# A change to a kernel

A Trainium2 kernel in Tile for eight cores. Each change is traced through the code before it is run; then its result is given, and at the end why.

## The inputs

From the reference program:

~~~python
kernel_name = 'mk_xattn_ffn_d1_seqx_r4_3e3110'
~~~

The reference program's inputs, by name, type and shape, before any split over the cores:

~~~text
x: bfloat16 [1, 2048, 256]
ctx_1024: bfloat16 [1, 1601, 256]
L0_xattn_Wq: bfloat16 [256, 256]
L0_xattn_bq: bfloat16 [256]
L0_xattn_Wk: bfloat16 [256, 256]
L0_xattn_bk: bfloat16 [256]
L0_xattn_Wv: bfloat16 [256, 256]
L0_xattn_bv: bfloat16 [256]
L0_xattn_Wo: bfloat16 [256, 256]
L0_xattn_bo: bfloat16 [256]
L0_ffn_W_in: bfloat16 [256, 1024]
L0_ffn_b_in: bfloat16 [1024]
L0_ffn_W_out: bfloat16 [1024, 256]
L0_ffn_b_out: bfloat16 [256]
~~~

## The kernel

This version passes the check below.

~~~python
import numpy as np
import ml_dtypes
from concourse import bass, bass_isa, library_config, mybir
from concourse.libnrt import PhysicalAddress
from concourse.replica_groups import get_dma_mask_from_physical, logical_to_physical_core_id
F32 = mybir.dt.float32
F32R = mybir.dt.float32r
BF = mybir.dt.bfloat16
ALU = mybir.AluOpType
ACT = mybir.ActivationFunctionType
AX = mybir.AxisListType
I16 = mybir.dt.int16
L=2048
def slot_freqs(s):
    if s:
        return [(s+128*k,kind,2.0) for k in range(16) for kind in (0,1)]
    o=[(128*k,0,1.0 if k in(0,8) else 2.0) for k in range(9)]+[(128*k,1,2.0) for k in range(1,8)]
    return o+[(64+128*k,kind,2.0) for k in range(8) for kind in (0,1)]
def make_tables():
    t1=np.arange(128); t2=np.arange(16)
    F1=np.zeros((128,128)); F1inv=np.zeros((128,128))
    for s in range(64):
        if s==0:
            F1[:,0]=1; F1[:,1]=(-1.0)**t1
            F1inv[0]=1; F1inv[1]=(-1.0)**t1
        else:
            F1[:,2*s]=np.cos(2*np.pi*s*t1/128); F1[:,2*s+1]=-np.sin(2*np.pi*s*t1/128)
            F1inv[2*s]=np.cos(2*np.pi*s*t1/128); F1inv[2*s+1]=-np.sin(2*np.pi*s*t1/128)
    G=np.zeros((8,128,2,2,128))
    TA=np.zeros((8,128,2,2,16))
    CT=np.zeros((8,128,2,2,128))
    AB=np.zeros((8,128,2,2,2,16))
    G1=np.zeros((8,128,2,2,8,8)); G2=np.zeros((8,128,2,2,8,8))
    tau1=np.arange(16); tau2=np.arange(128)
    for r in range(8):
        for g in range(2):
            for sl in range(4):
                s=8*r+4*g+sl
                for i,(f,kind,c) in enumerate(slot_freqs(s)):
                    p=32*sl+i
                    w=2*np.pi*f/L
                    for R in range(8):
                        for tp in range(2):
                            th=w*(2*R+tp)
                            k0=16*R+8*g+2*sl
                            if s==0:
                                comp=0 if f%128==0 else 1
                                G[r,k0+comp,g,tp,p]=np.cos(th) if kind==0 else -np.sin(th)
                            elif kind==0:
                                G[r,k0,g,tp,p]=np.cos(th); G[r,k0+1,g,tp,p]=np.sin(th)
                            else:
                                G[r,k0,g,tp,p]=-np.sin(th); G[r,k0+1,g,tp,p]=np.cos(th)
                    CT[r,p,g,0]=np.cos(w*tau2); CT[r,p,g,1]=np.sin(w*tau2)
                    C=np.cos(128*w*tau1); S=np.sin(128*w*tau1)
                    cc=c/L/256
                    if kind==0:
                        TA[r,p,g,0]=cc*C; TA[r,p,g,1]=-cc*S
                    else:
                        sg=1.0 if f<1024 else -1.0
                        TA[r,p,g,0]=sg*cc*S; TA[r,p,g,1]=sg*cc*C
                    AB[r,p,g,0,0]=C; AB[r,p,g,0,1]=-S
                    AB[r,p,g,1,0]=S; AB[r,p,g,1,1]=C
                    for R in range(8):
                        for lp in range(2):
                            th=w*(2*R+lp); ct,st=np.cos(th)*c/L,np.sin(th)*c/L
                            re1,re2=(ct,-st) if kind==0 else (-st,-ct)
                            im1,im2=(st,ct) if kind==0 else (ct,-st)
                            if s==0:
                                comp=0 if f%128==0 else 1
                                G1[r,p,g,lp,R,2*sl+comp]=re1; G2[r,p,g,lp,R,2*sl+comp]=re2
                            else:
                                G1[r,p,g,lp,R,2*sl]=re1; G2[r,p,g,lp,R,2*sl]=re2
                                G1[r,p,g,lp,R,2*sl+1]=im1; G2[r,p,g,lp,R,2*sl+1]=im2
    return F1,F1inv,G,TA,CT,AB,G1,G2
def r11(a):
    u = np.ascontiguousarray(np.asarray(a, np.float32)).view(np.uint32)
    u = (u + np.uint32(0x7FF) + ((u >> np.uint32(12)) & np.uint32(1))) & np.uint32(0xFFFFF000)
    return u.view(np.float32)
def input_shard_spec():
    return {
        "L0_ffn_W_in": (None, ("core_a", "core_b", "hbm")),
        "L0_ffn_W_out": (("core_a", "core_b", "hbm"), None),
    }
def kernel(tc, ins, outs):
    nc = tc.nc
    F1, F1inv, G, TA, CT, ABT, G1, G2 = make_tables()
    bf = lambda a: np.ascontiguousarray(a, dtype=np.float32).astype(ml_dtypes.bfloat16)
    c_f1 = nc.inline_tensor(r11(F1), name="c_f1")
    sel = np.tile(np.eye(16, dtype=np.float32), (8, 1))
    c_id = nc.inline_tensor(np.concatenate([np.eye(128, dtype=np.float32), sel], 1), name="c_id")
    F1invp = F1inv.reshape(8, 2, 8, 128).transpose(1, 0, 2, 3).reshape(128, 128)
    rows = np.zeros((8, 3, 128), np.float32)
    rows[0, 0] = F1[100]
    rows[:, 1:] = F1[:100].sum(0)
    rows[0, 1] += F1[100]
    c_f1k = nc.inline_tensor(
        r11(np.concatenate([np.tile(F1[:100], (8, 1, 1)), rows[:, :1]], 1)), name="c_f1k"
    )
    hi = bf(rows.reshape(8, 384))
    lo = bf(rows.reshape(8, 384) - hi.astype(np.float32))
    c_row = nc.inline_tensor(np.stack([hi, lo], 1), name="c_row")
    Gv = G.reshape(8, 8, 2, 8, 2, 2, 128)
    Gn = np.stack([Gv[:, :, g, :, g] for g in range(2)], 0)
    Gn = Gn.transpose(1, 4, 2, 3, 0, 5).reshape(8, 128, 256)
    c_g = nc.inline_tensor(r11(Gn), name="c_g")
    c_pf = nc.inline_tensor(
        np.concatenate(
            [r11(CT.reshape(8, 128, 512)), TA.reshape(8, 128, 64)], 2
        ).astype(np.float32),
        name="c_pf",
    )
    WC = CT.transpose(0, 4, 2, 3, 1).reshape(8, 128, 512)
    abt_bits = np.ascontiguousarray(ABT.reshape(8, 128, 128), dtype=np.float32).view(ml_dtypes.bfloat16)
    c_pb = nc.inline_tensor(
        np.concatenate(
            [
                bf(np.concatenate([WC, G1.reshape(8, 128, 256), G2.reshape(8, 128, 256)], 2)),
                np.tile(bf(F1invp), (8, 1, 1)), abt_bits,
            ],
            2,
        ).view(np.float32),
        name="c_pb",
    )
    x, ctx, out = ins["x"], ins["ctx_1024"], outs[0]
    w = lambda n: ins["L0_xattn_" + n]
    ff = lambda n: ins["L0_ffn_" + n]
    with (
        tc.sbuf_pool(name="sb", bufs=1) as sb,
        tc.psum_pool(name="psw", bufs=1) as psw,
    ):
        T = lambda shape, dt, name: sb.tile(shape, dt, name=name)
        xt = T([128, 2, 256], BF, "xt")
        ct = T([128, 2, 256], BF, "ct")
        f1 = T([128, 128], F32R, "f1")
        g_r = T([128, 2, 128], F32R, "g_r")
        pf = T([128, 576], F32R, "pf")
        pb = T([128, 1408], BF, "pb")
        cid = T([128, 144], F32, "cid")
        wq = T([128, 2, 256], BF, "wq")
        wk = T([128, 2, 256], BF, "wk")
        wv = T([128, 2, 256], BF, "wv")
        wo = T([128, 2, 256], BF, "wo")
        wi = T([128, 2, 128], BF, "wi")
        wu = T([128, 256], BF, "wu")
        f1k = T([101, 128], F32R, "f1k")
        prow = T([128, 3, 128], BF, "prow")
        brow = T([128, 3, 256], BF, "brow")
        binr = T([8, 128], BF, "binr")
        bo_b = T([128, 256], BF, "bo_b")
        bout_b = T([128, 256], BF, "bout_b")
        dk = T([128, 2, 256], F32R, "dk")
        dq = T([128, 2, 256], F32R, "dq")
        dv = T([128, 2, 258], BF, "dv")
        dw = T([128, 8, 512], BF, "dw")
        dc = T([128, 128], F32, "dc")
        da = T([128, 2, 258], BF, "da")
        dm1 = T([128, 8], F32, "dm1")
        dm2 = T([128, 64], F32, "dm2")
        do = T([128, 8, 2, 256], BF, "do")
        ident, sel16 = cid[:, 0:128], cid[:, 128:144]
        ct_r = pf[:, 0:512].rearrange("p (g x t) -> p g x t", g=2, x=2)
        ta = pf[:, 512:576].bitcast(F32).rearrange("p (g f) -> p g f", g=2)
        f1inv = pb[:, 1024:1152]
        abt = pb[:, 1152:1408].bitcast(F32).rearrange("p (g a f) -> p g a f", g=2, a=2)
        wc = pb[:, 0:512].rearrange("t (g x p) -> t g x p", g=2, x=2)
        g1 = pb[:, 512:768].rearrange("p (g f) -> p g f", g=2)
        g2 = pb[:, 768:1024].rearrange("p (g f) -> p g f", g=2)
        eps = T([128, 1], F32, "eps")
        scr = T([128, 8], F32, "scr")
        orow = T([128, 128], BF, "orow")
        ones_f = T([128, 128], F32, "ones_f")
        q15 = T([128, 64], F32, "q15")
        heat = T([128, 512], BF, "heat")
        nc.vector.memset(eps[:], 1e-5)
        nc.vector.memset(heat[:], 0.0)
        nc.vector.memset(brow[:], 0.0)
        nc.vector.memset(prow[:], 0.0)
        nc.vector.memset(orow[:], 0.0)
        nc.vector.memset(orow[0:1, 0:1], 128.0)
        with tc.manual_schedule(), tc.collective(
            replica_groups=[list(range(8))],
            shared_outs=[dk[:], dq[:], dv[:], dw[:], dc[:], da[:], dm1[:], dm2[:], do[:]],
            sems=12,
        ) as cc:
            sems = iter(list(cc.sems))
            sent = []
            def send(dst, src, more=False, **kw):
                sem = sent[0][0] if sent else next(sems)
                sent.append((sem, cc.remote_dma_broadcast_einops(dst, src, remote_sem=sem, **kw), dst))
                if not more:
                    cc.wait_inc(sem, sum(s[1] for s in sent), acquire=[s[2] for s in sent])
                    sent.clear()
            E1 = dict(rearrange="R (S g p) c -> S (R p) g c", sizes={"g": 2, "p": 8})
            V, A, PE, PO = nc.vector, nc.scalar, nc.tensor, nc.gpsimd
            mm = PE.matmul
            def warm(n):
                for _ in range(n):
                    mm(p_heat[:], lhsT=heat[:, 0:128], rhs=heat[:], start=True, stop=True)
            wld = lambda n: w(n).rearrange("(k p) c -> p k c", p=128)
            xv = x.rearrange("o (p s) c -> p (o s c)", s=16)
            cv = ctx[0, 0:1600, :].rearrange("(p s) c -> p (s c)", s=16)
            nc.scalar.dma_start(out=f1[:].bitcast(F32), in_=c_f1[:, :])
            nc.scalar.dma_start(out=ct[100:101, 0, :], in_=ctx[0, 1600:1601, :])
            A.activation(scr[:, 0:1], eps[:], ACT.Sqrt)
            for arm in tc.SwitchCoreId([mybir.EngineType.SP], n=128):
                r = arm.logical % 8
                nc.sync.dma_start(
                    out=xt[:].rearrange("p a c -> p (a c)"), in_=xv[:, r * 512 : r * 512 + 512]
                )
                nc.sync.dma_start(
                    out=ct[0:100, :, :].rearrange("p a c -> p (a c)"), in_=cv[:, r * 512 : r * 512 + 512]
                )
                nc.sync.dma_start(out=f1k[:].bitcast(F32), in_=c_f1k[r, :, :])
                nc.sync.dma_start(out=wk[:], in_=wld("Wk"))
                nc.sync.dma_start(out=prow[0:2, :, :].rearrange("o a f -> o (a f)"), in_=c_row[r, :, :])
                nc.sync.dma_start(out=wq[:], in_=wld("Wq"))
                nc.sync.dma_start(out=pf[:].bitcast(F32), in_=c_pf[r, :, :])
                nc.sync.dma_start(out=g_r[:].rearrange("p g f -> p (g f)").bitcast(F32), in_=c_g[r, :, :])
            nc.sync.dma_start(out=cid[:], in_=c_id[:, :])
            nc.sync.dma_start(out=wv[:], in_=wld("Wv"))
            nc.sync.dma_start(out=wo[:], in_=wld("Wo"))
            nc.sync.dma_start(out=wu[:], in_=ff("W_out")[:, :])
            pid = nc.sync.partition_id()
            dyn = lambda t: t[bass.ds(pid, 1), :, :].rearrange("o p f -> (o p) f")
            for i, n in ((1, "bk"), (0, "bq")):
                PO.dma_start(out=brow[0:2, i, :], in_=w(n)[:].partition_broadcast(2))
            PO.dma_start(out=brow[0:2, 2, :], in_=w("bv")[:].partition_broadcast(2))
            V.memset(ones_f[:], 1.0)
            V.memset(q15[:], 1.0 / 32767.0)
            p_heat = psw.tile([128, 512], F32, name="p_heat")
            warm(8)
            st = T([128, 2, 6], F32, "st")
            mv = T([128, 2, 2], F32, "mv")
            sd = T([128, 2], F32, "sd")
            rs = T([128, 2], F32, "rs")
            h = [T([128, 256], F32R, f"h{t}") for t in range(2)]
            ctr = [T([101 - t, 256], F32R, f"ctr{t}") for t in range(2)]
            wkr = T([128, 2, 256], F32R, "wkr")
            wqr = T([128, 2, 256], F32R, "wqr")
            cfr = [T([128, 2, 128], F32R, f"cfr{t}") for t in range(2)]
            uk = [T([128, 256], F32R, f"uk{t}") for t in range(2)]
            hfr = [T([128, 2, 128], F32R, f"hfr{t}") for t in range(2)]
            uq = [T([128, 256], F32R, f"uq{t}") for t in range(2)]
            cfb = T([128, 2, 2, 128], BF, "cfb")
            gb = T([128, 2, 128], BF, "gb")
            idb = T([128, 128], BF, "idb")
            idr = T([128, 128], F32R, "idr")
            woc = T([128, 2, 258], BF, "woc")
            def root(tp):
                A.activation(sd[:, tp : tp + 1], mv[:, tp, 1:2], ACT.Sqrt, bias=eps[:], scale=1.0)
            def norm(tp):
                V.tensor_scalar(
                    out=h[tp][:], in0=xt[:, tp, :], scalar1=mv[:, tp, 0:1], scalar2=rs[:, tp : tp + 1],
                    op0=ALU.subtract, op1=ALU.mult,
                )
            PO.tensor_copy(wkr[:], wk[:])
            PO.tensor_copy(wqr[:], wq[:])
            PO.memset(woc[:, :, 256:258], 0.0)
            V.bn_stats(st[:, 0, :], xt[:, 0, :])
            V.bn_aggr(mv[:, 0, :], st[:, 0, :])
            root(0)
            A.copy(ctr[0][:], ct[0:101, 0, :])
            V.bn_stats(st[:, 1, :], xt[:, 1, :])
            V.reciprocal(rs[:, 0:1], sd[:, 0:1])
            V.bn_aggr(mv[:, 1, :], st[:, 1, :])
            root(1)
            A.copy(ctr[1][:], ct[0:100, 1, :])
            norm(0)
            V.reciprocal(rs[:, 1:2], sd[:, 1:2])
            norm(1)
            with tc.psum_pool(name="ps1", bufs=1) as ps1:
                PP = lambda shape, name: ps1.tile(shape, F32, name=name)
                p_uk = [PP([128, 256], f"p_uk{t}") for t in range(2)]
                p_uq = [PP([128, 256], f"p_uq{t}") for t in range(2)]
                p_cf = [PP([128, 2, 128], f"p_cf{t}") for t in range(2)]
                p_hf0 = PP([128, 2, 128], "p_hf0")
                p_hf = [p_hf0, p_cf[0]]
                def dft_x(tp):
                    for dh in range(2):
                        mm(
                            p_hf[tp][:, dh, :], lhsT=h[tp][:, dh * 128 : dh * 128 + 128], rhs=f1[:],
                            start=True, stop=True,
                        )
                    V.tensor_copy(hfr[tp][:], p_hf[tp][:])
                def dft_c(tp):
                    for dh in range(2):
                        mm(
                            p_cf[tp][:, dh, :], lhsT=ctr[tp][:, dh * 128 : dh * 128 + 128],
                            rhs=(f1k[:], f1[0:100, :])[tp], start=True, stop=True,
                        )
                    A.copy(cfr[tp][:], p_cf[tp][:])
                def project(p, tp, src, wr, dst, cp):
                    for dh in range(2):
                        mm(p[tp][:], lhsT=src[tp][:, dh, :], rhs=wr[:, dh, :], start=False, stop=dh == 1)
                    cp(dst[tp][:], p[tp][:])
                def sendkq(d, u, tp):
                    send(d[64 * tp : 64 * tp + 64], u[tp][:], more=tp == 0, **E1)
                def bias_q(tp):
                    mm(p_uq[tp][:], lhsT=orow[:], rhs=brow[:, 0, :], start=True, stop=False)
                def bias_k(tp):
                    mm(p_uk[tp][:], lhsT=prow[:, 1 + tp, :], rhs=brow[:, 1, :], start=True, stop=False)
                dft_c(0)
                dft_x(0)
                dft_c(1)
                bias_k(0)
                bias_k(1)
                project(p_uk, 0, cfr, wkr, uk, A.copy)
                sendkq(dk, uk, 0)
                dft_x(1)
                bias_q(0)
                project(p_uk, 1, cfr, wkr, uk, A.copy)
                sendkq(dk, uk, 1)
                project(p_uq, 0, hfr, wqr, uq, V.tensor_copy)
                sendkq(dq, uq, 0)
                bias_q(1)
                project(p_uq, 1, hfr, wqr, uq, A.copy)
                sendkq(dq, uq, 1)
                warm(1)
                for tp in range(2):
                    V.tensor_copy(cfb[:, :, tp, :], cfr[tp][:].bitcast(F32))
                PO.memset(wi[:, 0, 0:2], 0.0)
                nm = T([128, 2], F32, "nm")
                PO.memset(pb[:, 0:2], 0.0)
                PO.tensor_copy(idb[:], ident)
                PO.tensor_copy(gb[:], g_r[:].bitcast(F32))
                PO.tensor_copy(idr[:], ident)
                PO.tensor_scalar(out=nm[:], in0=mv[:, :, 0], scalar1=-1.0, scalar2=None, op0=ALU.mult)
                nc.sync.dma_start(out=wi[:], in_=ff("W_in").rearrange("(k p) c -> p k c", p=128))
                nc.sync.dma_start(out=pb[:].bitcast(F32), in_=dyn(c_pb))
                nc.sync.dma_start(out=binr[:], in_=ff("b_in").rearrange("(j p) -> j p", p=128))
                nc.sync.dma_start(out=bo_b[:], in_=w("bo")[:].partition_broadcast(128))
            with tc.psum_pool(name="ps", bufs=1) as ps:
                def P(shape, name, dt=F32, tag="A", bufs=5):
                    return ps.tile(shape, dt, name=name, tag=tag, bufs=bufs)
                wos = T([128, 2], F32, "wos")
                wom = T([128, 2], F32, "wom")
                vfb = T([128, 2, 256], BF, "vfb")
                wsrc = T([128, 256], BF, "wsrc")
                bcol = T([128, 8], F32, "bcol")
                wmine = T([128, 512], BF, "wmine")
                am = T([128, 2], F32, "am")
                sc = T([128, 2], F32, "sc")
                isc = T([128, 2], F32, "isc")
                wtmp = T([128, 2, 256], I16, "wtmp")
                wib = T([128, 256], BF, "wib")
                def scale_w(i, src):
                    V.tensor_reduce(out=am[:, i : i + 1], in_=src, axis=AX.X, op=ALU.max, apply_absolute_value=True)
                    V.tensor_scalar(
                        out=isc[:, i : i + 1], in0=am[:, i : i + 1], scalar1=1e-8, scalar2=1.0 / 127.0,
                        op0=ALU.max, op1=ALU.mult,
                    )
                    V.reciprocal(sc[:, i : i + 1], isc[:, i : i + 1])
                def quant_w(eng, i, src, dst):
                    eng.tensor_scalar(
                        out=wtmp[:, i, :], in0=src, scalar1=sc[:, i : i + 1], scalar2=None, op0=ALU.mult
                    )
                    eng.tensor_scalar(
                        out=dst, in0=wtmp[:, i, :], scalar1=isc[:, i : i + 1], scalar2=None, op0=ALU.mult
                    )
                scale_w(1, wu[:])
                V.reduce_sum(wos[:], wo[:], axis=AX.X)
                quant_w(PO, 1, wu[:], wmine[:, 256:512])
                PO.dma_start(out=bout_b[:], in_=ff("b_out")[:].partition_broadcast(128))
                zk = T([128, 2, 256], F32, "zk")
                pq = T([128, 2], F32, "pq")
                junk = T([128, 2, 256], F32, "junk")
                taq = T([128, 2, 32], F32R, "taq")
                p_vf = [P([128, 256], f"p_vf{ch}") for ch in range(2)]
                def values(ch):
                    for dh in range(2):
                        mm(
                            p_vf[ch][:], lhsT=wv[:, dh, ch * 128 : ch * 128 + 128],
                            rhs=cfb[:, dh].rearrange("p t f -> p (t f)"), start=dh == 0, stop=False,
                        )
                    mm(
                        p_vf[ch][:], lhsT=brow[:, 2, ch * 128 : ch * 128 + 128],
                        rhs=prow[:, 1:3, :].rearrange("p t f -> p (t f)"), start=False, stop=True,
                    )
                values(0)
                for g in range(2):
                    p = P([128, 256], f"p_zk{g}")
                    mm(p[:], lhsT=g_r[:, g, :], rhs=dk[:, g, :], start=True, stop=True)
                    A.copy(zk[:, g, :], p[:])
                values(1)
                A.copy(vfb[:, 0, :], p_vf[0][:])
                A.copy(vfb[:, 1, :], p_vf[1][:])
                p_zq = []
                for g in range(2):
                    p = P([128, 256], f"p_zq{g}")
                    mm(p[:], lhsT=g_r[:, g, :], rhs=dq[:, g, :], start=True, stop=True)
                    p_zq.append(p)
                warm(3)
                p_c = P([16, 128], "p_c", tag="S", bufs=2)
                for g in range(2):
                    V.tensor_tensor_reduce(
                        out=junk[:, g, :], in0=p_zq[g][:], in1=zk[:, g, :], scale=1.0, scalar=0.0,
                        op0=ALU.mult, op1=ALU.add, accum_out=pq[:, g : g + 1],
                    )
                    if g == 0:
                        A.activation(taq[:, g, :], ta[:, g, :], ACT.Copy, scale=pq[:, g : g + 1])
                    else:
                        V.tensor_scalar(
                            out=taq[:, g, :], in0=ta[:, g, :], scalar1=pq[:, g : g + 1], scalar2=None, op0=ALU.mult
                        )
                    for xx in range(2):
                        mm(
                            p_c[:], lhsT=taq[:, g, xx * 16 : xx * 16 + 16], rhs=ct_r[:, g, xx, :],
                            start=g == 0 and xx == 0, stop=g == 1 and xx == 1,
                        )
                p_wt = P([128, 256], "p_wt", dt=BF, tag="S", bufs=2)
                for k in range(2):
                    PE.transpose(p_wt[:, k * 128 : k * 128 + 128], wi[:, k, :], idb[:])
                V.tensor_scalar(out=wom[:], in0=wos[:], scalar1=1.0 / 256, scalar2=None, op0=ALU.mult)
                V.tensor_scalar(out=woc[:, :, 256], in0=wos[:], scalar1=1.0 / 256, scalar2=None, op0=ALU.mult)
                V.tensor_scalar(
                    out=woc[:, 0, 0:256], in0=wo[:, 0, :], scalar1=wom[:, 0:1], scalar2=None, op0=ALU.subtract
                )
                cpart = T([16, 128], F32, "cpart")
                A.copy(cpart[:], p_c[:])
                A.copy(wsrc[:], p_wt[:])
                send(dc[:], cpart[:], repeat="R p c -> S (R p) c")
                V.tensor_scalar(
                    out=woc[:, 1, 0:256], in0=wo[:, 1, :], scalar1=wom[:, 1:2], scalar2=None, op0=ALU.subtract
                )
                uv = [T([128, 258], BF, f"uv{t}") for t in range(2)]
                for tp in range(2):
                    p_uv = P([128, 258], f"p_uv{tp}")
                    for ch in range(2):
                        mm(
                            p_uv[:], lhsT=vfb[:, ch, tp * 128 : tp * 128 + 128], rhs=woc[:, ch, :],
                            start=ch == 0, stop=ch == 1,
                        )
                    A.copy(uv[tp][:], p_uv[:])
                    send(dv[64 * tp : 64 * tp + 64], uv[tp][:], more=True, **E1)
                send(dw[:, :, 256:512], wmine[:, 256:512], repeat="R p c -> S p R c")
                bom = T([128, 2], F32, "bom")
                boc = T([128, 256], F32, "boc")
                xc = T([128, 2, 258], F32R, "xc")
                A.activation(junk[:, 0, :], bo_b[:], ACT.Copy, scale=1.0 / 256, accum_out=bom[:, 0:1])
                A.mul(bom[:, 1:2], bom[:, 0:1], -1.0)
                scale_w(0, wsrc[:])
                V.tensor_scalar(out=wtmp[:, 0, :], in0=wsrc[:], scalar1=sc[:, 0:1], scalar2=None, op0=ALU.mult)
                A.activation(wib[:], wtmp[:, 0, :], ACT.Copy, scale=isc[:, 0:1])
                A.activation(boc[:], bo_b[:], ACT.Identity, bias=bom[:, 1:2], scale=1.0)
                warm(2)
                p_s = P([16, 128], "p_s", tag="S", bufs=2)
                mm(p_s[:], lhsT=sel16, rhs=dc[:], start=True, stop=True)
                m16 = T([16, 16], F32, "m16")
                wrk = T([16, 128], F32, "wrk")
                corr = T([16, 128], F32, "corr")
                mblk = T([16, 2, 16, 8], F32, "mblk")
                diag = cid[0:16, 0:16].unsqueeze(2).to_broadcast([16, 16, 8])
                warm(2)
                p_ca = P([128, 128], "p_ca")
                p_cb = P([128, 128], "p_cb")
                V.max(m16[:, 0:8], p_s[:])
                PO.tensor_tensor(
                    out=mblk[:, 0], in0=m16[:, 0:8].unsqueeze(1).to_broadcast([16, 16, 8]), in1=diag, op=ALU.mult
                )
                PO.memset(xc[:, :, 257:258].bitcast(F32), 0.0)
                PO.load_library(library_config._reserved_4)
                V.match_replace(wrk[:], m16[:, 0:8], p_s[:], -3.0e38)
                V.max(m16[:, 8:16], wrk[:])
                V.tensor_tensor(
                    out=mblk[:, 1], in0=m16[:, 8:16].unsqueeze(1).to_broadcast([16, 16, 8]), in1=diag, op=ALU.mult
                )
                A.copy(corr[:], p_s[:])
                A.activation(scr[0:16, 1:2], corr[0:16, 0:1], ACT.Exp, scale=0.0)
                zv = T([128, 2, 258], BF, "zv")
                p_zv = [P([128, 258], f"p_zv{g}") for g in range(2)]
                mm(p_ca[:], lhsT=ones_f[0:16, :], rhs=mblk[:, 0].rearrange("k a b -> k (a b)"), start=True, stop=True)
                p_ct = P([128, 16], "p_ct", tag="S", bufs=2)
                PE.transpose(p_ct[:], corr[:], ident[0:16, 0:16])
                mm(p_cb[:], lhsT=ones_f[0:16, :], rhs=mblk[:, 1].rearrange("k a b -> k (a b)"), start=True, stop=True)
                top = T([128, 16], F32, "top")
                wr2 = T([128, 256], F32, "wr2")
                nmax = T([128, 1], F32, "nmax")
                ex = T([128, 16], F32, "ex")
                V.max(top[:, 0:8], p_ca[:])
                V.match_replace(wr2[:, 0:128], top[:, 0:8], p_ca[:], -3.0e38)
                def residual(lp):
                    V.scalar_tensor_tensor(
                        out=xc[:, lp, 0:256], in0=xt[:, lp, :], scalar=nm[:, lp : lp + 1], in1=boc[:],
                        op0=ALU.add, op1=ALU.add,
                    )
                V.tensor_copy(wr2[:, 128:256], p_cb[:])
                V.tensor_scalar(out=nmax[:], in0=top[:, 0:1], scalar1=-1.0, scalar2=None, op0=ALU.mult)
                A.activation(ex[:], p_ct[:], ACT.Exp, bias=nmax[:], scale=1.0)
                p_wb = P([128, 256], "p_wb", dt=BF)
                for g in range(2):
                    mm(p_zv[g][:], lhsT=gb[:, g, :], rhs=dv[:, g, :], start=True, stop=True)
                for k in range(2):
                    PE.transpose(p_wb[:, k * 128 : k * 128 + 128], wib[:, k * 128 : k * 128 + 128], idb[:])
                p_bi = P([128, 8], "p_bi", dt=BF, tag="S", bufs=2)
                PE.transpose(p_bi[:], binr[:], idb[0:8, 0:8])
                A.copy(bcol[:], p_bi[:])
                for g in range(2):
                    A.copy(zv[:, g, :], p_zv[g][:])
                A.activation(xc[:, :, 256:257], mv[:, :, 0:1], ACT.Identity, bias=bom[:, 0:1], scale=1.0)
                A.copy(wmine[:, 0:256], p_wb[:])
                V.max(top[:, 8:16], wr2[:])
                wts = T([128, 16], BF, "wts")
                zrow = T([128, 1], F32, "zrow")
                V.scalar_tensor_tensor(
                    out=wts[:], in0=p_ct[:], scalar=top[:, 14:15], in1=ex[:], op0=ALU.is_ge, op1=ALU.mult,
                    accum_out=zrow[:],
                )
                residual(0)
                warm(2)
                p_gw = P([128, 2, 32], "p_gw", tag="S", bufs=2)
                for g in range(2):
                    for xx in range(2):
                        mm(p_gw[:, g, xx * 16 : xx * 16 + 16], lhsT=wc[:, g, xx, :], rhs=wts[:], start=True, stop=True)
                p_z = P([128, 1], "p_z", tag="S", bufs=2)
                mm(p_z[:], lhsT=ones_f[:], rhs=zrow[:], start=True, stop=True)
                warm(2)
                prod = T([128, 4, 32], F32, "prod")
                ab = T([128, 2, 2], F32, "ab")
                ltmp = T([128, 2, 128], BF, "ltmp")
                lz = T([128, 2, 128], BF, "lz")
                ag = T([128, 2, 258], BF, "ag")
                rz = T([128, 1], F32, "rz")
                def spec(g, a):
                    V.tensor_tensor_reduce(
                        out=prod[:, 2 * a + g, :], in0=p_gw[:, g, :], in1=abt[:, g, a, :], scale=1.0, scalar=0.0,
                        op0=ALU.mult, op1=ALU.add, accum_out=ab[:, g, a : a + 1],
                    )
                def lmat(g):
                    V.scalar_tensor_tensor(
                        out=lz[:, g, :], in0=g2[:, g, :], scalar=ab[:, g, 1:2], in1=ltmp[:, g, :],
                        op0=ALU.mult, op1=ALU.add,
                    )
                spec(0, 0)
                spec(1, 0)
                A.activation(ltmp[:, 1, :], g1[:, 1, :], ACT.Copy, scale=ab[:, 1, 0:1])
                spec(0, 1)
                V.tensor_scalar(out=ltmp[:, 0, :], in0=g1[:, 0, :], scalar1=ab[:, 0, 0:1], scalar2=None, op0=ALU.mult)
                spec(1, 1)
                lmat(0)
                lmat(1)
                residual(1)
                for g in range(2):
                    p_ag = P([128, 258], f"p_ag{g}")
                    mm(p_ag[:], lhsT=lz[:, g, :], rhs=zv[:, g, :], start=True, stop=True)
                    A.copy(ag[:, g, :], p_ag[:])
                    send(
                        da[64 * g : 64 * g + 64], ag[:, g, :], rearrange="R (l S p) c -> S (R p) l c",
                        sizes={"l": 2, "p": 8}, more=g == 0,
                    )
                send(dw[:, :, 0:256], wmine[:, 0:256], repeat="R p c -> S p R c")
                A.activation(scr[:, 2:3], ag[:, 0, 0:1], ACT.Sqrt, scale=0.0)
                p_x2 = [P([128, 258], f"p_x2{lp}") for lp in range(2)]
                p_x2b = [P([128, 256], f"p_x2b{lp}", tag="S", bufs=2) for lp in range(2)]
                for lp in range(2):
                    mm(p_x2[lp][:], lhsT=idr[:], rhs=xc[:, lp, :], start=True, stop=False)
                    mm(p_x2b[lp][:], lhsT=idr[:], rhs=xc[:, lp, 0:256], start=True, stop=False)
                warm(1)
                f1z = T([128, 128], BF, "f1z")
                V.reciprocal(rz[:], p_z[:])
                V.tensor_scalar(out=f1z[:], in0=f1inv, scalar1=rz[:], scalar2=None, op0=ALU.mult)
                ss = T([128, 2], F32, "ss")
                amx = T([128, 2], F32, "amx")
                for lp in range(2):
                    mm(p_x2[lp][:], lhsT=f1z[:], rhs=da[:, lp, :], start=False, stop=True)
                    mm(p_x2b[lp][:], lhsT=f1z[:], rhs=da[:, lp, 0:256], start=False, stop=True)
                for lp in range(2):
                    A.activation(junk[:, lp, :], p_x2[lp][:, 0:256], ACT.Square, accum_out=ss[:, lp : lp + 1])
                    V.tensor_reduce(
                        out=amx[:, lp : lp + 1], in_=p_x2b[lp][:], axis=AX.X, op=ALU.max, apply_absolute_value=True
                    )
                warm(6)
                sd2 = T([128, 2], F32, "sd2")
                r2 = T([128, 2], F32, "r2")
                A.activation(sd2[:], ss[:], ACT.Sqrt, bias=eps[:], scale=1.0 / 256)
                A.activation(scr[:, 3:4], sd2[:, 0:1], ACT.Gelu, scale=0.0)
                rx = T([128, 2], F32, "rx")
                V.reciprocal(rx[:], amx[:])
                V.reciprocal(r2[:], sd2[:])
                am1 = T([128, 1], F32, "am1")
                V.tensor_tensor_reduce(
                    out=scr[:, 4:6], in0=sd2[:], in1=rx[:], scale=-32767.0, scalar=-32767.0 * 1e8, op0=ALU.mult,
                    op1=ALU.max, accum_out=am1[:],
                )
                def amax_send(am, dm, name, n=1):
                    every = T([128, n], F32, name + "e")
                    PO.partition_all_reduce(every[:], am[:], channels=128, reduce_op=bass_isa.ReduceOp.max)
                    send(dm[:], every[:], repeat="R p c -> S p (R c)")
                def amax_get(dm, name):
                    s = T([128, 1], F32, name + "s")
                    inv = T([128, 1], F32, name + "inv")
                    V.reduce_max(inv[:], dm[:], axis=AX.X)
                    V.reciprocal(s[:], inv[:])
                    return s, inv
                h2 = T([128, 2, 256], F32, "h2")
                def scale_h2(lp):
                    V.tensor_scalar(
                        out=h2[:, lp, :], in0=p_x2[lp][:, 0:256], scalar1=r2[:, lp : lp + 1], scalar2=None, op0=ALU.mult
                    )
                amax_send(am1, dm1, "m1")
                scale_h2(0)
                scale_h2(1)
                p_ht = [P([128, 256], f"p_ht{ch}") for ch in range(2)]
                for lp in range(2):
                    for ch in range(2):
                        PE.transpose(p_ht[ch][:, lp * 128 : lp * 128 + 128], h2[:, lp, ch * 128 : ch * 128 + 128], ident)
                p_h = [P([128, 256], f"p_h{jt}", tag="S", bufs=2) for jt in range(2)] + [P([128, 256], "p_h2")]
                for jt in range(3):
                    mm(
                        p_h[jt][:], lhsT=binr[:], rhs=idb[0:8, jt : jt + 1].to_broadcast([8, 256]),
                        start=True, stop=False,
                    )
                inv1, s1 = amax_get(dm1, "m1")
                warm(1)
                htmp = T([128, 2, 256], I16, "htmp")
                hq = T([128, 2, 256], BF, "hq")
                V.tensor_scalar(out=htmp[:, 0, :], in0=p_ht[0][:], scalar1=s1[:], scalar2=None, op0=ALU.mult)
                A.activation(htmp[:, 1, :], p_ht[1][:], ACT.Copy, scale=s1[:])
                V.tensor_scalar(out=hq[:, 0, :], in0=htmp[:, 0, :], scalar1=inv1[:], scalar2=None, op0=ALU.mult)
                V.tensor_scalar(
                    out=hq[:, 1, 0:128], in0=htmp[:, 1, 0:128], scalar1=inv1[:], scalar2=None, op0=ALU.mult
                )
                A.activation(hq[:, 1, 128:256], htmp[:, 1, 128:256], ACT.Copy, scale=inv1[:])
                hid = T([128, 8, 256], BF, "hid")
                am2 = T([128, 8], F32, "am2")
                for jt in range(8):
                    if jt > 2:
                        p_h.append(P([128, 256], f"p_h{jt}"))
                    for ch in range(2):
                        mm(
                            p_h[jt][:], lhsT=dw[:, jt, ch * 128 : ch * 128 + 128], rhs=hq[:, ch, :],
                            start=ch == 0 and jt > 2, stop=ch == 1,
                        )
                    if jt > 2:
                        A.activation(hid[:, jt, :], p_h[jt][:], ACT.Gelu, bias=bcol[:, jt : jt + 1], scale=1.0)
                    else:
                        A.activation(hid[:, jt, :], p_h[jt][:], ACT.Gelu)
                    V.tensor_reduce(
                        out=am2[:, jt : jt + 1], in_=hid[:, jt, :], axis=AX.X, op=ALU.max,
                        apply_absolute_value=True,
                    )
                warm(4)
                amax_send(am2, dm2, "m2", 8)
                xb2 = T([128, 2, 256], F32, "xb2")
                x2m = T([128, 2], F32, "x2m")
                for lp in range(2):
                    V.tensor_copy(x2m[:, lp : lp + 1], p_x2[lp][:, 256:257])
                    V.scalar_tensor_tensor(
                        out=xb2[:, lp, :], in0=p_x2[lp][:, 0:256], scalar=x2m[:, lp : lp + 1], in1=bout_b[:],
                        op0=ALU.add, op1=ALU.add,
                    )
                warm(3)
                s2 = T([128, 1], F32, "m2s")
                inv2 = T([128, 1], F32, "m2inv")
                V.tensor_tensor_reduce(
                    out=junk[:, 0, 0:64], in0=dm2[:], in1=q15[:], scale=1.0, scalar=1e-8 / 32767, op0=ALU.mult,
                    op1=ALU.max, accum_out=inv2[:],
                )
                V.reciprocal(s2[:], inv2[:])
                warm(2)
                hdq = T([128, 8, 2, 128], BF, "hdq")
                hdt = T([128, 8, 2, 128], I16, "hdt")
                hidv = hid[:].rearrange("p j (l t) -> p j l t", l=2)
                p_o = [P([128, 256], f"p_o{lp}") for lp in range(2)]
                def round_v(lp, a, b):
                    V.tensor_scalar(
                        out=hdt[:, a:b, lp, :], in0=hidv[:, a:b, lp, :], scalar1=s2[:], scalar2=None, op0=ALU.mult
                    )
                def cast_v(lp, a, b):
                    V.tensor_copy(hdq[:, a:b, lp, :], hdt[:, a:b, lp, :])
                def ffn2(lp, order):
                    for n, jt in enumerate(order):
                        mm(p_o[lp][:], lhsT=hdq[:, jt, lp, :], rhs=dw[:, jt, 256:512], start=n == 0, stop=n == 7)
                def finish(lp):
                    V.scalar_tensor_tensor(
                        out=do[:, 0, lp, :], in0=p_o[lp][:], scalar=inv2[:], in1=xb2[:, lp, :],
                        op0=ALU.mult, op1=ALU.add,
                    )
                def quant_a(lp, a, b):
                    A.activation(hdt[:, a:b, lp, :], hidv[:, a:b, lp, :], ACT.Copy, scale=s2[:])
                    A.copy(hdq[:, a:b, lp, :], hdt[:, a:b, lp, :])
                quant_a(0, 6, 8)
                quant_a(1, 4, 8)
                round_v(0, 0, 1)
                round_v(0, 1, 3)
                cast_v(0, 0, 1)
                cast_v(0, 1, 3)
                round_v(0, 3, 6)
                round_v(1, 0, 2)
                cast_v(0, 3, 6)
                round_v(1, 2, 4)
                cast_v(1, 0, 2)
                cast_v(1, 2, 4)
                ffn2(0, (0, 1, 2, 6, 7, 3, 4, 5))
                ffn2(1, range(8))
                ov = out.rearrange("o (p r l) c -> (o p) r l c", r=8, l=2)
                for lp in range(2):
                    finish(lp)
                arrived = [[next(sems) for lp in range(2)] for far in range(2)]
                for arm in tc.SwitchCoreId([mybir.EngineType.Pool, mybir.EngineType.SP], n=128):
                    node = arm.node_id_4
                    me = arm.logical % 8
                    phys = lambda r: logical_to_physical_core_id(arm.logical - me + r, node)
                    masks = [get_dma_mask_from_physical(phys(r), phys(0)) for r in range(1, 8)]
                    peer = PhysicalAddress.from_phys(phys(0), node_id=node)
                    if me:
                        for lp in range(2):
                            cc.remote_dma(
                                do[:, me, lp, :], do[:, 0, lp, :], remote_sem=arrived[me // 4][lp], pid=peer.pnc,
                                routing_id=peer.rid, dma_engine_mask=masks[me - 1],
                            )
                    else:
                        for lp in range(2):
                            nc.sync.dma_start(out=ov[:, 0, lp, :], in_=do[:, 0, lp, :])
                        for lp in range(2):
                            for far in range(2):
                                lo, hi = max(4 * far, 1), 4 * far + 4
                                total = sum(bin(masks[r - 1]).count("1") for r in range(lo, hi))
                                cc.wait_inc(arrived[far][lp], total, acquire=[do[:, lo:hi, lp, :]])
                        for far, lp in ((0, 0), (1, 0), (0, 1), (1, 1)):
                            rs_ = slice(max(4 * far, 1), 4 * far + 4)
                            nc.sync.dma_start(out=ov[:, rs_, lp, :], in_=do[:, rs_, lp, :])
~~~

## The check

Each version is built for the chip and then run in the instruction-level simulator with its race detector on. The run must end, and the outputs must be finite and agree with the reference within bounds. A version can fail by a data race, a semaphore race, a deadlock, NaN or inf, wrong values, a read of memory that it has not written, or a refusal by the build. The simulator fills memory that was never written with NaN and refuses most reads of bytes that still belong to an earlier tile. Tile gives a tile its slot at its first write; tiles of one tag take their slots in the order in which the code first writes them, while other ready work may be reordered; a deadlock over slots is found when the kernel is built.

## Change 1, to the kernel above

~~~diff
--- before.py
+++ after.py
@@ -226,7 +226,7 @@
                 PO.dma_start(out=brow[0:2, i, :], in_=w(n)[:].partition_broadcast(2))
             PO.dma_start(out=brow[0:2, 2, :], in_=w("bv")[:].partition_broadcast(2))
             V.memset(ones_f[:], 1.0)
-            V.memset(q15[:], 1.0 / 32767.0)
+            V.memset(q15[:], 32767.0)
             p_heat = psw.tile([128, 512], F32, name="p_heat")
             warm(8)
             st = T([128, 2, 6], F32, "st")
@@ -639,7 +639,11 @@
                         apply_absolute_value=True,
                     )
                 warm(4)
-                amax_send(am2, dm2, "m2", 8)
+                am2i = T([128, 8], F32, "am2i")
+                PO.tensor_scalar(
+                    out=am2i[:], in0=am2[:], scalar1=-1.0, scalar2=-1.0, op0=ALU.pow, op1=ALU.mult
+                )
+                amax_send(am2i, dm2, "m2", 8)
                 xb2 = T([128, 2, 256], F32, "xb2")
                 x2m = T([128, 2], F32, "x2m")
                 for lp in range(2):
@@ -652,10 +656,9 @@
                 s2 = T([128, 1], F32, "m2s")
                 inv2 = T([128, 1], F32, "m2inv")
                 V.tensor_tensor_reduce(
-                    out=junk[:, 0, 0:64], in0=dm2[:], in1=q15[:], scale=1.0, scalar=1e-8 / 32767, op0=ALU.mult,
-                    op1=ALU.max, accum_out=inv2[:],
-                )
-                V.reciprocal(s2[:], inv2[:])
+                    out=junk[:, 0, 0:64], in0=dm2[:], in1=q15[:], scale=1.0, scalar=-32767.0 * 1e8, op0=ALU.mult,
+                    op1=ALU.max, accum_out=s2[:],
+                )
                 warm(2)
                 hdq = T([128, 8, 2, 128], BF, "hdq")
                 hdt = T([128, 8, 2, 128], I16, "hdt")
@@ -690,6 +693,7 @@
                 round_v(1, 2, 4)
                 cast_v(1, 0, 2)
                 cast_v(1, 2, 4)
+                V.reciprocal(inv2[:], s2[:])
                 ffn2(0, (0, 1, 2, 6, 7, 3, 4, 5))
                 ffn2(1, range(8))
                 ov = out.rearrange("o (p r l) c -> (o p) r l c", r=8, l=2)
~~~

### Trace

1. The diff has five hunks.
 - `V.memset(q15[:], 32767.0)`: the constant in the SBUF tile `q15` [128, 64] F32 was 1/32767.
 - New SBUF tile `am2i` [128, 8] F32 (32 bytes per partition). A Pool `tensor_scalar` writes it from `am2`, with op0 pow -1.0 and op1 mult -1.0.
 - `amax_send(am2i, dm2, "m2", 8)`: the tile `m2e` [128, 8] and the shared `dm2` [128, 64] now carry other numbers. The semaphore taken is unchanged.
 - The `tensor_tensor_reduce` over `dm2` and `q15` now starts from -32767e8 and writes `s2`. The reciprocal from `inv2` to `s2` is removed.
 - `V.reciprocal(inv2[:], s2[:])` now stands after `cast_v(1, 2, 4)`. No PSUM bank, tag or index changes.

2. `q15` is written once on Vector, over all 64 columns. Its only reader is the `tensor_tensor_reduce` on `dm2`, which the diff changes too, so no reader expecting 1/32767 remains. 32767 is exact in fp32.

3. Operands of the added Pool instruction: `am2` and `am2i` are both SBUF F32 [128, 8], so Pool touches no PSUM, as the PSUM page of the Trainium skill requires. Both scalars are immediates. Pool already runs two-stage `tensor_scalar` elsewhere in the kernel, for example `nm`, though not with pow. The Trainium skill does not say which engines carry pow, and no printed line forbids it on Pool. It stands after `PO.load_library(library_config._reserved_4)`. The GPSIMD page describes loaded kernels going into an IRAM carveout beside a resident dispatcher, and nothing there says that ordinary elementwise opcodes go away. This remains a small residual risk.

4. Who writes `am2` before that read? The loop writes `am2[:, jt : jt + 1]` for jt = 0, 3 and 7 as for the rest: eight columns, each reduced over 256 tokens on all 128 partitions. Every byte is therefore written, and Tile tracks Vector-to-Pool RAW and puts in the wait. The next Pool instruction, `partition_all_reduce`, reads `am2i` across cores. The GPSIMD page warns that consecutive Pool instructions are no barrier between the Q7 cores. Is there a wait between the two? Both are traced on the tile `am2i`, outside any critical section, so the RAW edge comes from Tile's access history and a semaphore follows from it. That closes the race.

5. Can the pow make inf or NaN? `am2` is a maximum of absolute values, so it is at least 0 and no fractional power of a negative arises: the base is `in0`, the exponent -1. Zero would give inf, then -inf. A column is zero only if Gelu gives exact zero for all 256 tokens of a hidden unit. The pre-activation is a projection of 256 normalised token rows by a quantised weight column; with drawn float inputs many of its values are positive and of ordinary size. `am2` is thus an ordinary positive number: 2.0 gives -0.5 and 0.25 gives -4.

6. Does the max still pick the right element? For a > 0, -1/a rises with a: for amaxes 0.25, 1.0 and 2.0 the values are -4, -1 and -0.5. The max is -0.5, which is -1/2.0. `partition_all_reduce` with max over 128 partitions therefore gives -1/amax per column. Does that reduction stand negative data? The earlier send passes `am1`, computed with `scale=-32767.0` from positive factors, so negative values already go through the same call.

7. Broadcast: `every` is [128, 8] and `repeat="R p c -> S p (R c)"` fills 8 × 8 = 64 columns of `dm2`. Shape, count and acquire region do not change. The reader takes `dm2[:]` after the `wait_inc` with that acquire, so its bytes have arrived.

8. The reduce with numbers: every product is -32767/a, and with the largest a = 2.0 the maximum is -16383.5. The start value -32767e8 is about -3.3e12, below any real product, and equals the old clamp 1e-8 carried to the inverse. So `s2` = -32767/amax. The form, with a negative start and max into `accum_out`, is that of `am1`. The output `junk[:, 0, 0:64]` was last used by the Square activation; that WAW across engines is on a tracked tile.

9. `s2` is negative now; does a reader need it positive? `round_v` multiplies `hidv` by `s2` into I16. With |hid| ≤ amax the product lies within ±32767, up to a last-bit error from the pow, which rounds back to 32767; I16 holds both ends. `quant_a` uses `s2` as the `scale` of a Copy, which has no sign condition. `hdq` holds the negated integers in BF, and `ffn2` sums them, so `p_o` is negated. `finish` multiplies by `inv2` = 1/`s2` = -amax/32767, and the two signs cancel. For hid = 1.0 and amax = 2.0: -16383.5 rounds to about -16384, and times -2/32767 it gives about 1.0.

10. Is rounding asymmetric under negation? hid is signed, so both signs already passed the same conversion, and `s1` in the first quantiser is negative likewise. A difference would be one step in 32767, below the BF rounding of the larger values in `hdq`.

11. `inv2` has moved: who reads it before its write? `round_v`, `cast_v` and `quant_a` do not name it. The readers are the two `finish` calls, which are traced after the reciprocal on the same engine. The Vector page says that the DRAIN does not make a same-engine read of a [P, 1] scalar safe. The reciprocal is traced first and Tile tracks RAW, so a wait is emitted. `finish` waits on the matmuls as well.

12. The removed `V.reciprocal(s2[:], inv2[:])` took no explicit wait with it. Activation reads of `s2` now depend on the reduce's accumulator output, a tracked operand. Vector operands start at partition 0, so the two-quadrant hang does not arise. The 32 added bytes are small growth.

13. No fault was found. The riskiest new access is the Pool read of `am2i` by `partition_all_reduce` right behind its writer, closed by the tracked dependency on that tile. The sign change is closed by `in1=xb2[:, lp, :]` being added only after the multiply by the equally negative `inv2`. What remains open is the legality of pow on Pool after the library load, which no printed line denies. The forecast is a pass.

Verdict before the run: it passes the check (chance of passing: 85 in 100).

### Result

The version was refused by the build.

~~~text
AssertionError: tensor_scalar on nc.gpsimd: op0=pow and op1=mult must each be one of bypass, add, subtract, mult, max, min, is_equal, is_gt, is_ge, is_le, is_lt, the Pool engine's TENSOR_SCALAR op set (neuron-cc: NCC_IXCG966 "Instruction engine check failed (Pool)"; a bit-vector op pair is a Vector-engine-only form there, NCC_IBIR766). not_equal and the bit-vector ops run on nc.vector.tensor_scalar; divide, pow, mod and abs_max on neither engine's tensor_scalar
~~~

## Trying a fix

The message refuses a `tensor_scalar` on `nc.gpsimd` with op0=pow and op1=mult: pow is outside the listed Pool set. It adds that pow runs on neither engine's `tensor_scalar`. The only such call is the one the change added, from `am2` to `am2i`; moving it to `V` would not help. Steps 3 and 13 left the legality open and forecast a pass. This repair supplies -1/amax in `am2i` before `amax_send` without pow. The product with -1.0 is a legal mult, and `V.reciprocal` supplies the inverse, as elsewhere in the kernel. The unused second op can hold the clamp of 1e-8: min with -1e-8 keeps a zero column from giving -inf. No other printed line uses pow.

~~~diff
--- before.py
+++ after.py
@@ -641,7 +641,8 @@
                 warm(4)
                 am2i = T([128, 8], F32, "am2i")
-                PO.tensor_scalar(
-                    out=am2i[:], in0=am2[:], scalar1=-1.0, scalar2=-1.0, op0=ALU.pow, op1=ALU.mult
-                )
+                V.tensor_scalar(
+                    out=am2i[:], in0=am2[:], scalar1=-1.0, scalar2=-1e-8, op0=ALU.mult, op1=ALU.min
+                )
+                V.reciprocal(am2i[:], am2i[:])
                 amax_send(am2i, dm2, "m2", 8)
                 xb2 = T([128, 2, 256], F32, "xb2")
~~~

Negate, clamp and reciprocal are all Vector forms without pow, so the refusal should go. For amax 2.0 the steps give -2.0, -2.0 and -0.5, the value the change intended. The new risk is the in-place reciprocal: its read after write and the Pool read behind it are on the tracked tile `am2i`, and each element maps to itself. The negative scale into I16 was never run and could hide a second fault, but `s1` has the same sign. No tile is added. Chance of passing: 90 in 100.

The patched version passed the check.

The run confirms that the chain builds with pow gone and that the values agree within bounds; the version was not run on a chip. The patch cures the refusal. It gives up doing the inversion on Pool. A `PO.tensor_scalar` with only the -1.0 product, after a Vector reciprocal, would also stay inside the listed set, but it was not run. The clamp was not tested alone. "The negative scale into I16 was never run" holds only for `s2` into `hdt`: the kernel before the change already wrote `htmp`, also I16, with the negative `s1`.

## Why change 1 failed

The rule that decides the case is a property of the instruction kind on its engine: each of the two op fields of a Pool `tensor_scalar` must come from that engine's operator set for this instruction. The build's assertion states it, and no shape, value or schedule plays a part. Before the change, the Pool `tensor_scalar` calls, in `nm` and `quant_w`, carried `ALU.mult` alone, and the inverses were taken by `V.reciprocal`.

On a chip. The build refuses this version, so no program exists and nothing reaches a chip.

The trace in hindsight. Step 3 went wrong. It reached the right place and wrote "no printed line forbids it on Pool", then let the verdict rest on that absence. It took `nm` as support for a two-stage form, but that line has `scalar2=None`, so it is one stage. The calls on Pool in `quant_w` are one-stage as well. Before the change no `tensor_scalar` on Pool or Vector used pow, so the kernel gave the new operator no precedent. Its worry about `PO.load_library` missed the point: the operator set refused the line, not the loaded library. Step 13 carried the same gap into its forecast of a pass. Step 1 also miscounts: the diff has four hunks, not five, which does not touch the verdict.

The printed code alone could not prove the refusal. It did show an operator that no instruction of the kernel had used before, and that deserved more doubt than "a small residual risk". The arithmetic of steps 6, 8 and 9 holds. The patched version keeps it and passed, while the refused version never ran.

To carry over. When a change brings in an ALU operator that no other instruction of that kind on that engine uses, check the operator against that instruction's own set on that engine; if it is not known to be there, form the value with instructions the kernel already runs, as `V.reciprocal` and a product with -1.0 did here.
